# PSUM layout of the rank stage: a third bank for the match matmuls, with the spill-count and slot-transpose outputs put in one bank

A Trainium2 kernel in raw Bass, reviewed for correctness before it was run.

## The reference

~~~python
import numpy as np
import jax
import jax.numpy as jnp
def _softmax(x, axis=-1):
    return jax.nn.softmax(x, axis=axis)
def _gelu(x):
    return jax.nn.gelu(x, approximate=True)
def _silu(x):
    return jax.nn.silu(x)
def _sigmoid(x):
    return jax.nn.sigmoid(x)
def _layernorm(x, axis=-1, eps=1e-05):
    m = jnp.mean(x, axis=axis, keepdims=True)
    v = jnp.var(x, axis=axis, keepdims=True)
    return (x - m) / jnp.sqrt(v + eps)
def _scatter_add(tgt, idx, src, axis=0):
    return tgt.at[idx].add(src)
def _segment_sum(src, seg, n):
    return jax.ops.segment_sum(src, seg, n)
kernel_name = 'mk_gnn_preln_d2_gnn_r8_369c3f'
def setup_inputs(seed: int=0):
    np.random.seed(seed)
    _w = jnp.asarray
    def _rec_inputs():
        import jax
        import jax.numpy as jnp
        _gk = jax.random.key(seed)
        x = -0.0003713 + 1 * jax.random.normal(jax.random.fold_in(_gk, 1), (12500, 128), jnp.float32)
        src = jax.random.randint(jax.random.fold_in(_gk, 2), (200000,), 0, 12500, jnp.int32)
        dst = jax.random.randint(jax.random.fold_in(_gk, 3), (200000,), 0, 12500, jnp.int32)
        _o = jnp.argsort(dst, stable=True)
        src = src[_o]
        dst = dst[_o]
        edge_attr_32 = 0.000189758 + 1.00013 * jax.random.normal(jax.random.fold_in(_gk, 11), (200000, 32), jnp.float32)
        return (x, src, dst, edge_attr_32)
    x, src, dst, edge_attr_32 = _rec_inputs()
    def _L0_gnn_setup():
        import jax, jax.numpy as jnp
        import numpy as np
        N = 12500
        E = 200000
        H = 8
        C = 16
        DIM = 128
        EDGE_DIM = 32
        key = jax.random.key(seed)
        ks = jax.random.split(key, 7)
        s = 1.0 / np.sqrt(DIM)
        return {'x': jax.random.normal(ks[0], (N, DIM), dtype=jnp.float32), 'edge_index': jax.random.randint(ks[1], (2, E), 0, N, dtype=jnp.int32), 'edge_attr': jax.random.normal(ks[2], (E, EDGE_DIM), dtype=jnp.float32), 'Wq': jax.random.normal(ks[3], (H * C, DIM), dtype=jnp.float32) * s, 'Wk': jax.random.normal(ks[4], (H * C, DIM), dtype=jnp.float32) * s, 'Wv': jax.random.normal(ks[5], (H * C, DIM), dtype=jnp.float32) * s, 'We': jax.random.normal(ks[6], (H, EDGE_DIM), dtype=jnp.float32) * (1.0 / np.sqrt(EDGE_DIM))}
    _L0_gnn_all = _L0_gnn_setup()
    _L0_gnn_in = {k: v for k, v in _L0_gnn_all.items() if k in ('Wq', 'Wk', 'Wv', 'We')}
    del _L0_gnn_all
    def _L1_gnn_setup():
        import jax, jax.numpy as jnp
        import numpy as np
        N_NODES = 6250
        N_EDGES = 100000
        EPS = 1e-05
        def _gcn_norm(edge_index, num_nodes):
            loop = jnp.arange(num_nodes, dtype=edge_index.dtype)
            src = jnp.concatenate([edge_index[0], loop])
            dst = jnp.concatenate([edge_index[1], loop])
            deg = jax.ops.segment_sum(jnp.ones_like(dst, dtype=jnp.float32), dst, num_segments=num_nodes)
            dinv = jnp.where(deg > 0, jax.lax.rsqrt(deg), 0.0)
            norm = dinv[src] * dinv[dst]
            return (src, dst, norm)
        def _gcn_conv(x, W, b, src, dst, norm, num_nodes):
            h = x @ W
            msg = h[src] * norm[:, None]
            out = jax.ops.segment_sum(msg, dst, num_segments=num_nodes)
            return out + b
        def _batch_norm(x, gamma, beta):
            mean = jnp.mean(x, axis=0)
            var = jnp.mean((x - mean) ** 2, axis=0)
            return (x - mean) * jax.lax.rsqrt(var + EPS) * gamma + beta
        key = jax.random.key(seed)
        ks = jax.random.split(key, 16)
        s = 0.05
        return {'x': jax.random.uniform(ks[0], (N_NODES, 128), dtype=jnp.float32), 'edge_index': jax.random.randint(ks[1], (2, N_EDGES), 0, N_NODES, dtype=jnp.int32), 'W1': jax.random.normal(ks[2], (128, 256), dtype=jnp.float32) * s, 'b1': jnp.zeros((256,), jnp.float32), 'g1': jnp.ones((256,), jnp.float32), 'beta1': jnp.zeros((256,), jnp.float32), 'W2': jax.random.normal(ks[3], (256, 128), dtype=jnp.float32) * s, 'b2': jnp.zeros((128,), jnp.float32), 'g2': jnp.ones((128,), jnp.float32), 'beta2': jnp.zeros((128,), jnp.float32), 'W3': jax.random.normal(ks[4], (128, 128), dtype=jnp.float32) * s, 'b3': jnp.zeros((128,), jnp.float32), 'g3': jnp.ones((128,), jnp.float32), 'beta3': jnp.zeros((128,), jnp.float32)}
    _L1_gnn_all = _L1_gnn_setup()
    _L1_gnn_in = {k: v for k, v in _L1_gnn_all.items() if k in ('W1', 'b1', 'g1', 'beta1', 'W2', 'b2', 'g2', 'beta2', 'W3', 'b3', 'g3', 'beta3')}
    del _L1_gnn_all
    return {'x': x, 'src': src, 'dst': dst, 'edge_attr_32': edge_attr_32, 'L0_gnn_Wq': _L0_gnn_in['Wq'], 'L0_gnn_Wk': _L0_gnn_in['Wk'], 'L0_gnn_Wv': _L0_gnn_in['Wv'], 'L0_gnn_We': _L0_gnn_in['We'], 'L1_gnn_W1': _L1_gnn_in['W1'], 'L1_gnn_b1': _L1_gnn_in['b1'], 'L1_gnn_g1': _L1_gnn_in['g1'], 'L1_gnn_beta1': _L1_gnn_in['beta1'], 'L1_gnn_W2': _L1_gnn_in['W2'], 'L1_gnn_b2': _L1_gnn_in['b2'], 'L1_gnn_g2': _L1_gnn_in['g2'], 'L1_gnn_beta2': _L1_gnn_in['beta2'], 'L1_gnn_W3': _L1_gnn_in['W3'], 'L1_gnn_b3': _L1_gnn_in['b3'], 'L1_gnn_g3': _L1_gnn_in['g3'], 'L1_gnn_beta3': _L1_gnn_in['beta3']}
def reference(x, src, dst, edge_attr_32, L0_gnn_Wq, L0_gnn_Wk, L0_gnn_Wv, L0_gnn_We, L1_gnn_W1, L1_gnn_b1, L1_gnn_g1, L1_gnn_beta1, L1_gnn_W2, L1_gnn_b2, L1_gnn_g2, L1_gnn_beta2, L1_gnn_W3, L1_gnn_b3, L1_gnn_g3, L1_gnn_beta3):
    import jax
    import jax.numpy as jnp
    def _L0_gnn_ref(x, edge_index, edge_attr, Wq, Wk, Wv, We):
        import jax, jax.numpy as jnp
        import numpy as np
        N = 12500
        E = 200000
        H = 8
        C = 16
        DIM = 128
        EDGE_DIM = 32
        q = (x @ Wq.T).reshape(N, H, C)
        k = (x @ Wk.T).reshape(N, H, C)
        v = (x @ Wv.T).reshape(N, H, C)
        src, dst = (edge_index[0], edge_index[1])
        edge_bias = edge_attr @ We.T
        scores = jnp.einsum('ehc,ehc->eh', q[dst], k[src]) / np.sqrt(C) + edge_bias
        seg_max = jax.ops.segment_max(scores, dst, num_segments=N)
        ex = jnp.exp(scores - seg_max[dst])
        denom = jax.ops.segment_sum(ex, dst, num_segments=N)
        alpha = ex / denom[dst]
        msgs = v[src] * alpha[:, :, None]
        out = jax.ops.segment_sum(msgs, dst, num_segments=N)
        return out.reshape(N, H * C)
    def _L1_gnn_ref(x, edge_index, W1, b1, g1, beta1, W2, b2, g2, beta2, W3, b3, g3, beta3):
        import jax, jax.numpy as jnp
        import numpy as np
        N_NODES = 6250
        N_EDGES = 100000
        EPS = 1e-05
        def _gcn_norm(edge_index, num_nodes):
            loop = jnp.arange(num_nodes, dtype=edge_index.dtype)
            src = jnp.concatenate([edge_index[0], loop])
            dst = jnp.concatenate([edge_index[1], loop])
            deg = jax.ops.segment_sum(jnp.ones_like(dst, dtype=jnp.float32), dst, num_segments=num_nodes)
            dinv = jnp.where(deg > 0, jax.lax.rsqrt(deg), 0.0)
            norm = dinv[src] * dinv[dst]
            return (src, dst, norm)
        def _gcn_conv(x, W, b, src, dst, norm, num_nodes):
            h = x @ W
            msg = h[src] * norm[:, None]
            out = jax.ops.segment_sum(msg, dst, num_segments=num_nodes)
            return out + b
        def _batch_norm(x, gamma, beta):
            mean = jnp.mean(x, axis=0)
            var = jnp.mean((x - mean) ** 2, axis=0)
            return (x - mean) * jax.lax.rsqrt(var + EPS) * gamma + beta
        n = x.shape[0]
        src, dst, norm = _gcn_norm(edge_index, n)
        h = _gcn_conv(x, W1, b1, src, dst, norm, n)
        h = _batch_norm(jax.nn.relu(h), g1, beta1)
        h = _gcn_conv(h, W2, b2, src, dst, norm, n)
        h = _batch_norm(jax.nn.relu(h), g2, beta2)
        h = _gcn_conv(h, W3, b3, src, dst, norm, n)
        return _batch_norm(h, g3, beta3)
    edge_index = jnp.stack([src, dst])
    h = jnp.maximum(_layernorm(x, axis=-1), 0.0)
    x = x + _L0_gnn_ref(h, edge_index, edge_attr_32, L0_gnn_Wq, L0_gnn_Wk, L0_gnn_Wv, L0_gnn_We)
    h = jnp.maximum(_layernorm(x, axis=-1), 0.0)
    x = x + _L1_gnn_ref(h, edge_index, L1_gnn_W1, L1_gnn_b1, L1_gnn_g1, L1_gnn_beta1, L1_gnn_W2, L1_gnn_b2, L1_gnn_g2, L1_gnn_beta2, L1_gnn_W3, L1_gnn_b3, L1_gnn_g3, L1_gnn_beta3)
    return x
_drawn_inputs = setup_inputs
def setup_inputs(seed=0):
    import zlib
    import numpy as np
    out = dict(_drawn_inputs(seed))
    spreads = {'L1_gnn_b1': (0.0, 0.1),
     'L1_gnn_g1': (1.0, 0.2),
     'L1_gnn_beta1': (0.0, 0.1),
     'L1_gnn_b2': (0.0, 0.1),
     'L1_gnn_g2': (1.0, 0.2),
     'L1_gnn_beta2': (0.0, 0.272),
     'L1_gnn_b3': (0.0, 0.8),
     'L1_gnn_g3': (1.0, 0.2),
     'L1_gnn_beta3': (0.0, 0.1)}
    factors = {}
    for name, (base, spread) in spreads.items():
        noise = np.random.default_rng([zlib.crc32(name.encode()), seed]).standard_normal(out[name].shape)
        drawn = base * np.exp(spread * noise) if base else spread * noise
        out[name] = jnp.asarray(drawn.astype(out[name].dtype))
    for name, factor in factors.items():
        out[name] = (out[name] * factor).astype(out[name].dtype)
    return out
~~~

## The kernel before

This version passed the check below.

Parts that the change does not touch are left out, as marked.

~~~python
from contextlib import ExitStack
import concourse.bass as bass
from concourse import mybir
ALU = mybir.AluOpType
ACT = mybir.ActivationFunctionType
AX = mybir.AxisListType
F32 = mybir.dt.float32
BF16 = mybir.dt.bfloat16
I32 = mybir.dt.int32
U32 = mybir.dt.uint32
P = 128
W = 16
G = 4
J = 2
C = G * J
BLOCK = C * P
HEADS = 8
HC = 16
DIM = HEADS * HC
EDIM = 32
CH = 512
SENTINEL = 1 << 20
BIG = float(2 ** 100)
EPS = 1e-5
AUXD = 64
AUXROWS = 73
MSG = DIM + HEADS + 1
SLOTS = 4
SPAN_C = 28
SPAN = SPAN_C * P
CAP = 32
SLOT_C = 24
SPILL_C = 5
PLACE_C = SLOT_C + SPILL_C
TAIL_C = 4
WHOLE_C = SPAN_C + TAIL_C
GATHER_C = TAIL_C + SPILL_C
REST = 448
WIN = 240
TAIL_WIN = 64
FAR = 1 << 20
# ... lines 42 to 63 left out
class Step:
    def __init__(self, n, slot, nth, use, use_in_pass):
        self.n, self.slot, self.nth, self.use, self.use_in_pass = n, slot, nth, use, use_in_pass
    def freed(self, eng, sem, depth):
        if not (isinstance(self.n, int) and self.n < depth):
            eng.wait_ge(sem, self.nth - depth)
    def slot_freed(self, eng, sem, count):
        if not (isinstance(self.n, int) and self.use_in_pass == 0):
            eng.wait_ge(sem, (self.use - 1) * count)
def alone(eng):
    eng.nop(nofuse=True)
def steps(eng, total, slots, stages, pass_=None):
    most = max(lag for lag, _ in stages)
    first = 1 + -(-most // slots)
# ... lines 78 to 99 left out
def build(nc, sh, x, src_blocks, src_cols, src_rows, dst_nat, dst_spans, dst_cols, dst_groups, attr, wqkv, wet, w1, w2, w3, vecs,
          out):
    ctx = ExitStack()
    def dram(name, shape, dt=F32):
        return nc.dram_tensor(name, shape, dt, kind="Internal").ap()
    def sb(name, shape, dt=F32):
        return ctx.enter_context(nc.sbuf_tensor(name, shape, dt))
    with ctx:
# ... lines 108 to 132 left out
        with nc.sbuf_tensor("aux", [P, sh.NSW], F32) as aux, \
                nc.sbuf_tensor("rel0", [P, sh.RUNS], F32) as rel0, \
                nc.sbuf_tensor("off0", [P, sh.BLOCKS], F32) as off0, \
                nc.sbuf_tensor("base_i", [1, sh.RUNS], I32) as base_i, \
                nc.sbuf_tensor("first_f", [1, sh.BLOCKS], F32) as first_f, \
                nc.sbuf_tensor("first_i", [1, sh.BLOCKS], I32) as first_i, \
                nc.sbuf_tensor("passes_n", [1, 1], I32) as passes_n, \
                nc.sbuf_tensor("views_n", [P, 2], F32) as views_n, \
                nc.sbuf_tensor("mask_c", [P, C], F32) as mask_c, \
                nc.sbuf_tensor("iota_w", [P, W], F32) as iota_w, \
                nc.sbuf_tensor("iota_n", [P, P], F32) as iota_n:
# ... lines 144 to 148 left out
        with nc.sbuf_tensor("w1_sb", [P, 2, DIM], F32) as w1_sb, \
                nc.sbuf_tensor("w2_sb", [P, 2, DIM], F32) as w2_sb, \
                nc.sbuf_tensor("w3_sb", [P, DIM], F32) as w3_sb, \
                nc.sbuf_tensor("xs", [P, sh.TILES, 3 * DIM], BF16) as xs:
# ... lines 153 to 156 left out
def semaphores(nc, ctx):
# ... lines 158 to 162 left out
    def sem(name):
        made.append(nc.alloc_semaphore(name))
        return made[-1]
    return sem
def prepare(nc, sh, env):
# ... lines 168 to 170 left out
    with ExitStack() as c:
        def tile(name, shape, dt=F32):
            return c.enter_context(nc.sbuf_tensor(name, shape, dt))
# ... lines 174 to 239 left out
        def _(act):
            act.wait_ge(consts, 2)
            zero = env["zero_t"][:, 0:1].to_broadcast([P, sh.NSW])
            nc.scalar.activation(aux[:, :], zero, ACT.Copy).then_inc(zeroed, 1)
            nc.scalar.activation(state[:, :], zero, ACT.Copy).then_inc(zeroed, 1)
            act.wait_ge(zeroed, 2)
            nc.scalar.activation(aux[0:HEADS, :], low_t[:, 0:1].to_broadcast([HEADS, sh.NSW]), ACT.Copy
# ... lines 247 to 311 left out
def project(nc, sh, env):
    ident = env["ident"]
    with ExitStack() as c:
        def tile(name, shape, dt=F32):
            return c.enter_context(nc.sbuf_tensor("pj_" + name, shape, dt))
# ... lines 317 to 319 left out
        T = CH // P
# ... lines 321 to 331 left out
        h_ps = [c.enter_context(nc.psum_tensor(f"pj_hps{k}", [P, CH], F32)) for k in range(2)]
        p_ps = [c.enter_context(nc.psum_tensor(f"pj_pps{t}", [P, 512], F32)) for t in range(T)]
# ... lines 334 to 425 left out
        def _(act):
# ... lines 427 to 432 left out
            def relu(s):
                k, cw = s.slot, width(s.n)
                act.wait_ge(turned, s.nth)
                s.freed(act, projected[0], SLOTS)
                nc.scalar.activation(ht[:, k, 0:cw], h_ps[k % 2][:, 0:cw], ACT.Relu).then_inc(relud, 1)
            def split_out(s):
                k, t = s.slot, tiles(s)
# ... lines 440 to 442 left out
                for i in range(t):
                    act.wait_ge(projected[i], s.nth)
                    nc.scalar.activation(qs[:, k, i, :], p_ps[i][:, 0:DIM], ACT.Copy, scale=HC ** -0.5)
                    high = nc.scalar.activation(q3[:, k, i, 0, :], p_ps[i][:, 0:DIM], ACT.Copy, scale=HC ** -0.5)
                    nc.scalar.activation(kv[:, k, i, :], p_ps[i][:, DIM:3 * DIM], ACT.Copy).then_inc(read[i], 1)
                    if i == t - 1:
                        high.then_inc(q_sb, 1)
            steps(act, sh.CHUNKS, SLOTS, [(2, split_out), (1, relu), (0, root_var)])
def passes(eng, sh, env):
    n = eng.value_load(env["passes_n"][0:1, 0:1], min_val=1, max_val=sh.N)
    return eng.Fori(0, n)
def eng_loads(nc, eng, row, most):
    _, values = nc.values_load_multi_w_load_instructions(
        row, engines=[eng.engine], min_val=0, max_val=most,
# ... lines 457 to 483 left out
def attend(nc, sh, env):
    ident, state, aux = env["ident"], env["state"], env["aux"]
    with ExitStack() as c:
        def tile(name, shape, dt=F32):
            return c.enter_context(nc.sbuf_tensor("at_" + name, shape, dt))
        def psum(name):
            return c.enter_context(nc.psum_tensor("at_" + name, [P, 512], F32))
# ... lines 491 to 493 left out
        GAP = 3 * W
        HALF = HEADS // 2
# ... lines 496 to 568 left out
        MADE = 15
# ... lines 570 to 595 left out
        def _(pool):
# ... lines 597 to 614 left out
            nc.gpsimd.affine_select(out=sel_feat[:, :, :], in_=sel_feat[:, :, :], compare_op=ALU.not_equal, fill=1.0,
                                    base=0, pattern=[[0, HC], [-1, HEADS]], channel_multiplier=1).then_inc(made, 1)
            nc.gpsimd.tensor_copy(ident16[:, :], ident[:, :]).then_inc(made, 1)
            nc.gpsimd.tensor_scalar(identb[:, :], ident[:, :], BIG, None, ALU.mult).then_inc(made, 1)
            pool.wait_ge(made, MADE)
# ... lines 620 to 760 left out
        def _(pe):
            pe.wait_ge(made, MADE)
            pe.wait_ge(we_in, 16 * G)
            with passes(pe, sh, env) as w:
# ... lines 765 to 856 left out
                def turn_hot(s):
# ... lines 858 to 860 left out
                    alone(pe)
                    nc.tensor.matmul(hot_ps, hot[:, s.slot, :], ident16[:, :], start=True, stop=True).then_inc(hot_turned, 1)
                def turn_place(s):
                    pe.wait_ge(place_cast, s.nth)
# ... lines 865 to 881 left out
        def _(act):
            act.wait_ge(made, MADE)
            with passes(act, sh, env) as w:
# ... lines 885 to 890 left out
                def exp(s):
                    act.wait_ge(above_made, s.nth)
                    nc.scalar.activation(below[:, :], above[:, :], ACT.Relu, scale=-1.0).then_inc(below_made, 1)
                    act.wait_ge(below_made, s.nth)
                    s.freed(act, node_summed, 2)
# ... lines 896 to 898 left out
                def scale_exp(s):
                    act.wait_ge(m_read, 2 * s.nth)
                    nc.scalar.activation(fall[:, :], drop[:, :], ACT.Relu, scale=-1.0).then_inc(fall_made, 1)
                    act.wait_ge(fall_made, s.nth)
                    s.freed(act, scale_spread, 1)
# ... lines 904 to 909 left out
                def copy_max(s):
                    act.wait_ge(m_turned, s.nth)
                    s.freed(act, m_back, 1)
                    nc.scalar.activation(m_node[:, :], mt_ps, ACT.Copy).then_inc(m_copied, 1)
                def copy_scores(s):
                    act.wait_ge(sc_turned, s.nth)
                    s.freed(act, bc_made[1], 2)
                    nc.scalar.activation(sct[:, s.slot % 2, :], sct_ps, ACT.Copy).then_inc(sct_made, 1)
                def gain_exp(s):
                    act.wait_ge(short_made, s.nth)
                    nc.scalar.activation(less[:, :], short[:, :], ACT.Relu).then_inc(less_made, 1)
                    act.wait_ge(less_made, s.nth)
                    s.freed(act, nodes_made, 1)
                    nc.scalar.activation(gain[:, :], less[:, :], ACT.Exp, bias=env["zero_t"][:, :], scale=-1.0
                                         ).then_inc(gain_made, 1)
                def copy_hot(s):
                    k = s.slot
                    act.wait_ge(hot_turned, s.nth)
                    act.wait_ge(place_turned, s.nth)
                    nc.scalar.activation(hot_b[:, k, :], hot_ps, ACT.Copy).then_inc(hot_copied, 1)
                    nc.scalar.activation(hot_t[:, k, :], hot_ps, ACT.Copy).then_inc(hot_copied, 1)
                    nc.scalar.activation(miss_b[:, k, :], hot_ps, ACT.Identity, bias=env["neg1_t"][:, :]
                                         ).then_inc(hot_copied, 1)
                def cast_place(s):
                    act.wait_ge(place_made, s.nth)
                    nc.scalar.activation(place_b[:, s.slot, :], place[:, s.slot, :], ACT.Copy).then_inc(place_cast, 1)
                def widen_hot(s):
                    act.wait_ge(hot_made, s.nth)
# ... lines 938 to 941 left out
                def copy_place(s):
                    act.wait_ge(place_turned, s.nth)
                    nc.scalar.activation(place_t[:, s.slot, :], place_ps, ACT.Copy).then_inc(place_copied, 1)
                steps(act, sh.BLOCKS, SLOTS, [
                    (3, exp), (4, copy_count), (3, scale_exp), (3, copy_max), (2, copy_scores), (0, cast_place),
                    (3, gain_exp), (0, copy_hot), (0, copy_place), (0, widen_hot)], w)
def normalise(nc, sh, env):
    ident, state, aux = env["ident"], env["state"], env["aux"]
    with ExitStack() as c:
        def tile(name, shape, dt=F32):
            return c.enter_context(nc.sbuf_tensor("nm_" + name, shape, dt))
        def psum(name, shape, dt=F32):
            return [c.enter_context(nc.psum_tensor(f"nm_{name}{k}", shape, dt)) for k in range(2)]
# ... lines 955 to 957 left out
        T = CH // P
        R = HEADS + 1
# ... lines 960 to 987 left out
        def tiles(s):
            return width(s.n) // P
        def by_node(ps, t):
            return ps[:, 0:t * R].rearrange("p (t r) -> p t r", r=R)
        @block.sync
# ... lines 993 to 1120 left out
        def _(act):
            def copy_sums(s):
# ... lines 1123 to 1126 left out
                alone(act)
                nc.scalar.activation(dens[AUXD:AUXROWS, k, 0:cw], aux[AUXD:AUXROWS, cols], ACT.Copy
                                     ).then_inc(sums_made, 1)
                nc.scalar.activation(sums[:, k, 0:cw], state[:, cols], ACT.Copy).then_inc(sums_made, 1)
            def apply_norm(s):
                k, t = s.slot, tiles(s)
# ... lines 1133 to 1135 left out
                for i in range(t):
                    last = nc.scalar.activation(hn[:, k, i, :], x1[:, k, i, :], ACT.Relu, bias=shift[:, k, i:i + 1],
                                                scale=rstd[:, k, i:i + 1])
                last.then_inc(normed, 1)
# ... lines 1140 to 1150 left out
            def copy_dinv(s):
                act.wait_ge(d_turned, s.nth)
                s.slot_freed(act, dinv_out[s.slot], 16)
                nc.scalar.activation(dv[:, s.slot, 0:width(s.n)], di_ps[s.slot % 2][0:1, 0:width(s.n)], ACT.Copy
                                     ).then_inc(dinv_made, 1)
            def to_state(s):
                act.wait_ge(h_turned, s.nth)
                alone(act)
                nc.scalar.activation(state[:, bass.ds(s.n * CH, width(s.n))], ht_ps[s.slot % 2][:, 0:width(s.n)],
                                     ACT.Relu).then_inc(state_made, 1)
            steps(act, sh.CHUNKS, SLOTS, [(2, root_deg), (3, apply_norm), (0, copy_sums), (4, to_state), (3, copy_dinv), (2, root_var)])
def chunk_width(sh):
# ... lines 1163 to 1165 left out
def arrange(nc, sh, env):
    with ExitStack() as c:
        def tile(name, shape, dt=F32):
            return c.enter_context(nc.sbuf_tensor("ar_" + name, shape, dt))
        cols = sh.COLS
        kept = {
# ... lines 1172 to 1176 left out
            "left": tile("left", [P, cols]),
            "ident16": tile("ident16", [P, P], BF16),
            "iota_col": tile("iota_col", [P, P], BF16),
            "iota_chunk": tile("iota_chunk", [P, PLACE_C], BF16),
            "negi": tile("negi", [P, P], BF16),
            "later": tile("later", [P, P], BF16),
            "before": tile("before", [P, P], BF16),
        }
        survey(nc, sh, env, kept)
        rank(nc, sh, env, kept)
        remain(nc, sh, env, kept)
def survey(nc, sh, env, kept):
    with ExitStack() as c:
        def tile(name, shape, dt=F32):
            return c.enter_context(nc.sbuf_tensor("sv_" + name, shape, dt))
# ... lines 1192 to 1250 left out
        def _(pool):
# ... lines 1252 to 1258 left out
            nc.gpsimd.iota(kept["iota_chunk"][:, :], pattern=[[1, PLACE_C]], base=0, channel_multiplier=0,
                           allow_small_or_imprecise_dtypes=True)
            nc.gpsimd.tensor_scalar(kept["ident16"][:, :], ident[:, :], 1.0, None, ALU.mult)
            nc.gpsimd.tensor_scalar(kept["negi"][:, :], ident[:, :], -1024.0, None, ALU.mult)
            nc.gpsimd.memset(kept["later"][:, :], 1.0).then_inc(made, 1)
            nc.gpsimd.memset(kept["before"][:, :], 1.0).then_inc(made, 1)
            pool.wait_ge(made, 2)
            nc.gpsimd.affine_select(out=kept["later"][:, :], in_=kept["later"][:, :], compare_op=ALU.is_ge, fill=0.0,
                                    base=0, pattern=[[-1, P]], channel_multiplier=1)
            nc.gpsimd.affine_select(out=kept["before"][:, :], in_=kept["before"][:, :], compare_op=ALU.is_ge, fill=0.0,
                                    base=-1, pattern=[[1, P]], channel_multiplier=-1)
        @block.vector
        def _(dve):
# ... lines 1272 to 1293 left out
            nc.vector.tensor_scalar(kept["vals"][:, 1, :], lo_i[:, :], 1.0, None, ALU.add)
            nc.vector.tensor_scalar(kept["rbase"][:, :], hi_i[:, :], float(SLOT_C * P // CAP), 8192.0, ALU.is_ge,
                                    ALU.mult).then_inc(rbase_made, 1)
            dve.wait_ge(dst_in, 16)
# ... lines 1298 to 1324 left out
def rank(nc, sh, env, kept):
    with ExitStack() as c:
        def tile(name, shape, dt=F32):
            return c.enter_context(nc.sbuf_tensor("rk_" + name, shape, dt))
        def psum(name, n=None):
            made = [c.enter_context(nc.psum_tensor(f"rk_{name}{k}", [P, 512], F32)) for k in range(n or 1)]
# ... lines 1331 to 1334 left out
        BATCH = 4
        BATCHES = SPAN_C // BATCH
        PAY = 2 * PLACE_C + SPILL_C
# ... lines 1338 to 1346 left out
        queue = tile("queue", [P, SPAN_C + 1])
        iota_x = tile("iota_x", [P, P, SPAN_C], BF16)
        spill_n = tile("spill_n", [P, 1], BF16)
        ahead = tile("ahead", [P, 1])
        place = tile("place", [P, SPAN_C])
        over = tile("over", [P, SPAN_C])
        diff = tile("diff", [P, SPAN_C])
        slot = tile("slot", [P, SPAN_C])
        slot_i = tile("slot_i", [P, SPAN_C], I32)
        chunk_i = tile("chunk_i", [P, SPAN_C], I32)
        line_i = tile("line_i", [P, SPAN_C], I32)
        chunk_f = tile("chunk_f", [P, SPAN_C], BF16)
        line_f = tile("line_f", [P, 2, SPAN_C], BF16)
        ohc = tile("ohc", [P, PLACE_C, SPAN_C], BF16)
        ohw = tile("ohw", [P, 2, P, SPAN_C], BF16)
        pay = tile("pay", [P, 2, PAY, SPAN_C], BF16)
        placed = tile("placed", [P, 2, PAY])
        lo_b = tile("lo_b", [P, 2, SLOT_C], BF16)
        spill_f = tile("spill_f", [P, SPILL_C])
        spill_i = tile("spill_i", [P, 2, SPILL_C], U32)
        slots_b = tile("slots_b", [SLOT_C, 2, P], BF16)
        t_ps = psum("t", 2)
        r_ps = psum("r", 2)
        o_ps = psum("o")
        p_ps = psum("p", 2)
        s_ps = psum("s")
        ident16 = kept["ident16"]
        hi_in = [sem(f"hi_in{k}") for k in range(2)]
        node_out = [sem(f"node_out{k}") for k in range(2)]
        spill_out = [sem(f"spill_out{k}") for k in range(2)]
        slot_out = [sem(f"slot_out{k}") for k in range(2)]
        padded, oht_made, half_made, ranked = sem("padded"), sem("oht_made"), sem("half_made"), sem("ranked")
        halved = [sem(f"halved{k}") for k in range(6)]
        t_made = [sem(f"t_made{k}") for k in range(BATCHES)]
        tm_made = [sem(f"tm_made{k}") for k in range(BATCHES)]
        (rr_made, fits_made, spill_made, spilled, ahead_made, ahead_in, place_made, over_made, diff_made, cut_made,
         slot_made, chosen, int_made, chunk_cut, line_cut, chunk_cast, line_cast, ohc_made, ohw_made, pay_made, put,
         placed_made, lo_made, idx_made, idx_done, turned, slots_made) = (sem(s) for s in (
             "rr_made", "fits_made", "spill_made", "spilled", "ahead_made", "ahead_in", "place_made", "over_made",
             "diff_made", "cut_made", "slot_made", "chosen", "int_made", "chunk_cut", "line_cut", "chunk_cast", "line_cast",
             "ohc_made", "ohw_made", "pay_made", "put", "placed_made", "lo_made", "idx_made", "idx_done", "turned",
             "slots_made"))
        queued = sem("queued")
        block = c.enter_context(nc.Block())
        def here(s):
            return bass.ds(s.n * WHOLE_C, SPAN_C)
        @block.sync
        def _(sp):
            def load(s):
                s.freed(sp, oht_made, 2)
                alone(sp)
                sp.dma_start(hi_bc[:, s.slot, :], env["hi_tab"][bass.ds(s.n * WHOLE_C * P, SPAN)].unsqueeze(0)
                             .to_broadcast([P, SPAN])).then_inc(hi_in[s.slot], 16)
            def store(s):
                k = s.slot
                sp.wait_ge(placed_made, s.nth)
                alone(sp)
                sp.dma_start(env["node_tab"][bass.ds(s.n, 1), :, :].squeeze(0), placed[:, k, 0:PLACE_C]
                             ).then_inc(node_out[k], 16)
                sp.wait_ge(idx_done, s.nth)
                alone(sp)
                sp.dma_start(env["spill_tab"][bass.ds(s.n, 1), :, :].squeeze(0), spill_i[:, k, :]
                             ).then_inc(spill_out[k], 16)
                sp.wait_ge(slots_made, s.nth)
                alone(sp)
                sp.dma_start(env["slot_tab"][bass.ds(s.n, 1), :, :].squeeze(0), slots_b[:, k, :]
                             ).then_inc(slot_out[k], 16)
            steps(sp, sh.SPANS, 2, [(0, load), (4, store)])
# ... lines 1415 to 1427 left out
        def _(dve):
# ... lines 1429 to 1467 left out
            def spill_total(s):
                dve.wait_ge(queued, s.nth)
                s.freed(dve, ahead_made, 1)
                nc.vector.tensor_copy(spill_n[:, :], queue[:, SPAN_C:SPAN_C + 1]).then_inc(spilled, 1)
            def order_spill(s):
                dve.wait_ge(ahead_in, s.nth)
                nc.vector.tensor_scalar(over[:, :], queue[:, 0:SPAN_C], ahead[:, 0:1],
                                        float(SLOT_C * P), ALU.add, ALU.add).then_inc(over_made, 1)
            def differ(s):
                dve.wait_ge(over_made, s.nth)
# ... lines 1478 to 1509 left out
            def load_pay(s):
# ... lines 1511 to 1514 left out
                nc.vector.tensor_tensor(pay[:, k, 0:2 * PLACE_C, :].rearrange("p (v m) c -> p v m c", v=2),
                                        ohc[:, :, :].unsqueeze(1).to_broadcast([P, 2, PLACE_C, SPAN_C]),
                                        kept["vals"][:, :, here(s)].unsqueeze(2).to_broadcast(
                                            [P, 2, PLACE_C, SPAN_C]), ALU.mult).then_inc(pay_made, 1)
                nc.vector.tensor_tensor(pay[:, k, 2 * PLACE_C:PAY, :], ohc[:, SLOT_C:PLACE_C, :],
                                        kept["hi1"][:, here(s)].unsqueeze(1).to_broadcast([P, SPILL_C, SPAN_C]),
                                        ALU.mult).then_inc(pay_made, 1)
            def line_hot(q):
                def go(s):
                    if q == 0:
                        dve.wait_ge(line_cast, s.nth)
                        s.freed(dve, put, 2)
                    at = slice(q * P // 4, (q + 1) * P // 4)
                    op = nc.vector.tensor_tensor(ohw[:, s.slot, at, :], line_f[:, s.slot, :].unsqueeze(1).to_broadcast(
                        [P, P // 4, SPAN_C]), iota_x[:, at, :], ALU.is_equal)
                    if q == 3:
                        op.then_inc(ohw_made, 1)
                return go
            def spill_rows(s):
                dve.wait_ge(placed_made, s.nth)
                s.freed(dve, idx_done, 1)
                nc.vector.scalar_tensor_tensor(spill_f[:, :], placed[:, s.slot, 2 * PLACE_C:PAY], float(P),
                                               placed[:, s.slot, PLACE_C + SLOT_C:2 * PLACE_C], ALU.mult, ALU.add
                                               ).then_inc(idx_made, 1)
                dve.wait_ge(idx_made, s.nth)
                s.slot_freed(dve, spill_out[s.slot], 16)
                nc.vector.tensor_scalar(spill_i[:, s.slot, :], spill_f[:, :], 0.0, None, ALU.max).then_inc(idx_done, 1)
            steps(dve, sh.SPANS, 2, [
                (1, take_rank), (0, tile_hot), (1, test), (2, line_hot(0)), (1, spill), (0, halve(0)), (1, run_up),
                (0, halve(1)), (1, spill_total), (0, halve(2)), (2, line_hot(1)), (0, halve(3)), (0, halve(4)),
                (1, order_spill), (0, halve(5)), (1, differ), (0, count), (1, cut), (3, spill_rows), (1, choose),
                (2, line_hot(2)), (1, refuse), (2, line_hot(3)), (1, to_int), (1, split), (1, to_float),
                (1, chunk_hot), (1, load_pay)])
        @block.tensor
        def _(pe):
            def match(b):
                def go(s):
                    if b == 0:
                        pe.wait_ge(oht_made, s.nth)
                    ps = t_ps[(BATCHES * s.slot + b) % 2]
                    s.freed(pe, tm_made[b - 2 + BATCHES], 1) if b < 2 else pe.wait_ge(tm_made[b - 2], s.nth)
                    nc.tensor.matmul(ps[:, :].rearrange("p (c e) -> p c e", e=P), kept["negi"][:, :],
                                     kept["later"][:, :].unsqueeze(1).to_broadcast([P, BATCH, P]), start=True,
                                     stop=False, skip_group_check=True)
                    for i in range(BATCH):
                        v = oht[:, s.slot, (BATCH * b + i) * P:(BATCH * b + i + 1) * P]
                        last = nc.tensor.matmul(ps[:, i * P:(i + 1) * P], v, v, start=False, stop=i == BATCH - 1,
                                                skip_group_check=True)
                    last.then_inc(t_made[b], 1)
                return go
            def add_ranks(s):
                pe.wait_ge(half_made, s.nth)
                s.freed(pe, rr_made, 2)
                for b in range(BATCHES):
                    pe.wait_ge(tm_made[b], s.nth)
                    for ch in range(BATCH * b, BATCH * (b + 1)):
                        nc.tensor.matmul(r_ps[s.slot][:, ch:ch + 1], oht[:, s.slot, ch * P:(ch + 1) * P],
                                         before_c[:, s.slot, ch:ch + 1], start=True, stop=False,
                                         skip_group_check=True)
                        last = nc.tensor.matmul(r_ps[s.slot][:, ch:ch + 1], tm[:, s.slot, ch, :], ones, start=False,
                                                stop=True, skip_group_check=True)
                last.then_inc(ranked, 1)
            def count_ahead(s):
                pe.wait_ge(spilled, s.nth)
                s.freed(pe, ahead_in, 1)
                nc.tensor.matmul(o_ps[:, 0:1], kept["before"][:, :], spill_n[:, :], start=True, stop=True
                                 ).then_inc(ahead_made, 1)
            def put_down(s):
                k = s.slot
                pe.wait_ge(ohw_made, s.nth)
                pe.wait_ge(pay_made, 2 * s.nth)
                s.freed(pe, lo_made, 2)
                for ch in range(SPAN_C):
                    last = nc.tensor.matmul(p_ps[k][:, 0:PAY], ohw[:, k, :, ch], pay[:, k, :, ch], start=ch == 0,
                                            stop=ch == SPAN_C - 1)
                last.then_inc(put, 1)
            def turn(s):
                pe.wait_ge(lo_made, s.nth)
                s.freed(pe, slots_made, 1)
                nc.tensor.matmul(s_ps[0:SLOT_C, 0:P], lo_b[:, s.slot, :], ident16[:, :], start=True, stop=True
                                 ).then_inc(turned, 1)
            ones = kept["later"][:, 0:1]
            steps(pe, sh.SPANS, 2, [(0, match(0)), (0, match(1)), (0, match(2)), (1, count_ahead), (0, match(3)),
                                    (3, turn), (0, match(4)), (0, match(5)), (0, match(6)), (0, add_ranks),
                                    (2, put_down)])
        @block.scalar
        def _(act):
            def keep_earlier(b):
                def go(s):
                    act.wait_ge(t_made[b], s.nth)
                    if b == 0:
                        s.freed(act, ranked, 2)
                    nc.scalar.activation(tm[:, s.slot, BATCH * b:BATCH * (b + 1), :].rearrange("p c e -> p (c e)"),
                                         t_ps[(BATCHES * s.slot + b) % 2][:, :], ACT.Relu).then_inc(tm_made[b], 1)
                return go
            def copy_ahead(s):
                act.wait_ge(ahead_made, s.nth)
                s.freed(act, over_made, 1)
                nc.scalar.activation(ahead[:, :], o_ps[:, 0:1], ACT.Copy).then_inc(ahead_in, 1)
            def copy_placed(s):
                k = s.slot
                act.wait_ge(put, s.nth)
                s.slot_freed(act, node_out[k], 16)
                s.freed(act, idx_done, 2)
                s.freed(act, turned, 2)
                nc.scalar.activation(placed[:, k, :], p_ps[k][:, 0:PAY], ACT.Identity, bias=env["neg1_t"][:, :]
                                     ).then_inc(placed_made, 1)
                nc.scalar.activation(lo_b[:, k, :], p_ps[k][:, PLACE_C:PLACE_C + SLOT_C], ACT.Identity,
                                     bias=env["neg1_t"][:, :]).then_inc(lo_made, 1)
            def copy_slots(s):
                act.wait_ge(turned, s.nth)
                s.slot_freed(act, slot_out[s.slot], 16)
                nc.scalar.activation(slots_b[:, s.slot, :], s_ps[0:SLOT_C, 0:P], ACT.Copy).then_inc(slots_made, 1)
            steps(act, sh.SPANS, 2, [(3, copy_placed), (0, keep_earlier(0)), (0, keep_earlier(1)),
                                     (0, keep_earlier(2)), (1, copy_ahead), (0, keep_earlier(3)), (3, copy_slots),
                                     (0, keep_earlier(4)), (0, keep_earlier(5)), (0, keep_earlier(6))])
def remain(nc, sh, env, kept):
    with ExitStack() as c:
        def tile(name, shape, dt=F32):
            return c.enter_context(nc.sbuf_tensor("rm_" + name, shape, dt))
        cols = sh.COLS
        real = tile("real", [P, cols])
        most = tile("most", [P, 1])
        top = tile("top", [1, 1])
        top1 = tile("top1", [1, 1])
        top_i = tile("top_i", [1, 1], I32)
        win_i = tile("win_i", [1, 1], I32)
        turned = c.enter_context(nc.psum_tensor("rm_turned", [P, P], F32))
        new = semaphores(nc, c)
        left_out, real_made, most_made, most_turned, top_made, cut, cast, counted, done = (
            new("rm_" + s) for s in ("left_out", "real_made", "most_made", "most_turned", "top_made", "cut", "cast",
                                     "counted", "done"))
        block = c.enter_context(nc.Block())
        @block.sync
# ... lines 1649 to 1675 left out
def aggregate(nc, sh, layer, env):
    state, xs = env["state"], env["xs"]
    with ExitStack() as c:
        def tile(name, shape, dt=F32):
            return c.enter_context(nc.sbuf_tensor(f"ag{layer}_{name}", shape, dt))
# ... lines 1681 to 1683 left out
        PAIRS = SLOT_C // 2
        THIRD = SLOT_C * P // 3
        PER_THIRD = PAIRS // 3
        BY_DVE = (1, 4, 7, 10)
        PARTS = 4
        PART = -(-PLACE_C // PARTS)
        LAG = 2
        table = env["g_tabs"][layer]
        pick = tile("pick", [P, 2, SLOT_C * P], BF16)
        node = tile("node", [P, 2, PLACE_C + TAIL_C])
        idx = tile("idx", [P, 2, GATHER_C], U32)
# ... lines 1695 to 1707 left out
        pair_ps = [c.enter_context(nc.psum_tensor(f"ag{layer}_pair{k}", [P, 2, 512], F32)) for k in range(3)]
        sum_ps = [c.enter_context(nc.psum_tensor(f"ag{layer}_sum{k}", [P, 512], F32)) for k in range(2)]
# ... lines 1710 to 1724 left out
        units = sh.COLS
        def late_windows(eng):
            n = eng.value_load(env["left_n"][0:1, 0:1], min_val=1, max_val=sh.NSW // P)
            return eng.Fori(0, n)
        def late_units(eng):
            n = eng.value_load(env["left_n"][0:1, 1:2], min_val=1, max_val=units)
            return eng.Fori(0, n)
        def tail(s):
            return bass.ds(s.n * WHOLE_C + SPAN_C, TAIL_C)
        @block.sync
        def _(sp):
# ... lines 1736 to 1741 left out
            def load(s):
# ... lines 1743 to 1752 left out
                sp.dma_start(pick[:, k, :], env["slot_tab"][bass.ds(s.n, 1), :, :].rearrange("s c w -> s (c w)")
                             .to_broadcast([P, SLOT_C * P])).then_inc(slots_in[k], 16)
                s.freed(sp, hot_made[PARTS - 1], 2)
                alone(sp)
# ... lines 1757 to 1804 left out
        def _(dve):
            def take(j):
                def go(s):
                    k, at = s.slot, slice(j * THIRD, (j + 1) * THIRD)
                    if j == 0:
                        dve.wait_ge(slots_in[k], 16 * s.use)
                    nc.vector.tensor_scalar(pick[:, k, at], pick[:, k, at], env["iota_p"][:, 0:1], None,
                                            ALU.is_equal).then_inc(pick_made[j], 1)
                return go
# ... lines 1814 to 1880 left out
        def _(pe):
            def rows(p):
                def go(s):
# ... lines 1884 to 1889 left out
                    for ch in (2 * p, 2 * p + 1):
                        for j in range(P // CAP):
                            at = slice(j * CAP, (j + 1) * CAP)
                            last = nc.tensor.matmul(pair_ps[p % 3][at, ch % 2, 0:3 * DIM],
                                                    pick[:, k, ch * P + j * CAP:ch * P + (j + 1) * CAP],
                                                    xs[:, (P // CAP) * ch + j, :], start=True, stop=True,
# ... lines 1896 to 1960 left out
def transform(nc, sh, layer, env):
    ident, state, xs, vec = env["ident"], env["state"], env["xs"], env["vec_t"]
    w1, w2, w3 = env["weights"]
    with ExitStack() as c:
        def tile(name, shape, dt=F32):
            return c.enter_context(nc.sbuf_tensor(f"tr{layer}_{name}", shape, dt))
# ... lines 1967 to 1969 left out
        T = CH // P
# ... lines 1971 to 1990 left out
        z_ps = [[c.enter_context(nc.psum_tensor(f"tr{layer}_z{k}{h}", [P, CH], F32)) for h in range(2)]
                for k in range(2)] if layer == 0 else None
        o_ps, row_ps = ([c.enter_context(nc.psum_tensor(f"tr{layer}_{name}{k}", [P, CH], F32)) for k in range(2)]
# ... lines 1994 to 2119 left out
        def _(pe):
            def before(freed_by, made):
                def run(s):
                    cw = width(s.n)
# ... lines 2124 to 2169 left out
        def _(act):
            def nonlinear(made_by, made, used_by):
                def run(s):
# ... lines 2173 to 2176 left out
                    for h in range(halves):
                        src = z_ps[k % 2][h][:, 0:cw] if layer == 0 else state[:, cols_of(s)]
                        to = r[:, k, h, 0:cw] if layer == 0 else state[:, cols_of(s)]
                        nc.scalar.activation(to, src, act_fn, bias=vec[:, at + h:at + h + 1]).then_inc(made, 1)
                return run
            def high(s):
# ... lines 2183 to 2185 left out
                nc.scalar.activation(rows_at(s, 0), row_ps[k % 2][:, 0:cw].rearrange("p (t d) -> p t d", d=DIM),
                                     ACT.Copy).then_inc(split[0], 1)
            def middle(s):
                k, cw = s.slot, width(s.n)
                act.wait_ge(rested, s.nth)
                alone(act)
                nc.scalar.activation(rows_at(s, 1), rest[:, k, 0:cw // P, :], ACT.Copy).then_inc(split[1], 1)
            def copy_state(s):
                act.wait_ge(g_made, s.nth)
# ... lines 2195 to 2215 left out
def kernel(**inputs):
# ... lines 2217 to 2252 left out
    args = [nc.dram_tensor(k, v.shape, mybir.dt.from_np(v.dtype), kind="ExternalInput").ap()
            for k, v in arrays.items()]
    out = nc.dram_tensor("out", (sh.NS, DIM), F32, kind="ExternalOutput").ap()
# ... lines 2256 to 2259 left out
~~~

## The change

The rank stage gives the match products a third PSUM bank, so that the tensor engine can run further ahead of the scalar engine's Relu copies. To stay within eight banks, the one-column spill prefix `o_ps` and the 128-column slot transpose `s_ps` become disjoint column ranges of one bank, `os_ps`. Because seven batches per span do not divide by three, `match_freed` works out which earlier batch last used a bank and waits for that batch's copy.

~~~diff
--- before.py
+++ after.py
@@ -1364,13 +1364,13 @@
         lo_b = tile("lo_b", [P, 2, SLOT_C], BF16)
         spill_f = tile("spill_f", [P, SPILL_C])
         spill_i = tile("spill_i", [P, 2, SPILL_C], U32)
         slots_b = tile("slots_b", [SLOT_C, 2, P], BF16)
-        t_ps = psum("t", 2)
+        t_ps = psum("t", 3)
         r_ps = psum("r", 2)
-        o_ps = psum("o")
         p_ps = psum("p", 2)
-        s_ps = psum("s")
+        os_ps = psum("os")
+        o_ps, s_ps = os_ps[:, P:P + 1], os_ps[:, 0:P]
         ident16 = kept["ident16"]
         hi_in = [sem(f"hi_in{k}") for k in range(2)]
         node_out = [sem(f"node_out{k}") for k in range(2)]
         spill_out = [sem(f"spill_out{k}") for k in range(2)]
@@ -1389,8 +1389,18 @@
         queued = sem("queued")
         block = c.enter_context(nc.Block())
         def here(s):
             return bass.ds(s.n * WHOLE_C, SPAN_C)
+        def match_ps(s, b):
+            return t_ps[(BATCHES * s.slot + b) % 3]
+        def match_freed(eng, s, b):
+            at = BATCHES * s.slot + b
+            back = next(d for d in range(1, 2 * BATCHES) if (at - d) % (2 * BATCHES) % 3 == at % 3)
+            spans = -((b - back) // BATCHES)
+            if spans:
+                s.freed(eng, tm_made[(b - back) % BATCHES], spans)
+            else:
+                eng.wait_ge(tm_made[b - back], s.nth)
         @block.sync
         def _(sp):
             def load(s):
                 s.freed(sp, oht_made, 2)
@@ -1550,10 +1560,10 @@
             def match(b):
                 def go(s):
                     if b == 0:
                         pe.wait_ge(oht_made, s.nth)
-                    ps = t_ps[(BATCHES * s.slot + b) % 2]
-                    s.freed(pe, tm_made[b - 2 + BATCHES], 1) if b < 2 else pe.wait_ge(tm_made[b - 2], s.nth)
+                    ps = match_ps(s, b)
+                    match_freed(pe, s, b)
                     nc.tensor.matmul(ps[:, :].rearrange("p (c e) -> p c e", e=P), kept["negi"][:, :],
                                      kept["later"][:, :].unsqueeze(1).to_broadcast([P, BATCH, P]), start=True,
                                      stop=False, skip_group_check=True)
                     for i in range(BATCH):
@@ -1576,9 +1586,9 @@
                 last.then_inc(ranked, 1)
             def count_ahead(s):
                 pe.wait_ge(spilled, s.nth)
                 s.freed(pe, ahead_in, 1)
-                nc.tensor.matmul(o_ps[:, 0:1], kept["before"][:, :], spill_n[:, :], start=True, stop=True
+                nc.tensor.matmul(o_ps, kept["before"][:, :], spill_n[:, :], start=True, stop=True
                                  ).then_inc(ahead_made, 1)
             def put_down(s):
                 k = s.slot
                 pe.wait_ge(ohw_made, s.nth)
@@ -1590,9 +1600,9 @@
                 last.then_inc(put, 1)
             def turn(s):
                 pe.wait_ge(lo_made, s.nth)
                 s.freed(pe, slots_made, 1)
-                nc.tensor.matmul(s_ps[0:SLOT_C, 0:P], lo_b[:, s.slot, :], ident16[:, :], start=True, stop=True
+                nc.tensor.matmul(s_ps[0:SLOT_C, :], lo_b[:, s.slot, :], ident16[:, :], start=True, stop=True
                                  ).then_inc(turned, 1)
             ones = kept["later"][:, 0:1]
             steps(pe, sh.SPANS, 2, [(0, match(0)), (0, match(1)), (0, match(2)), (1, count_ahead), (0, match(3)),
                                     (3, turn), (0, match(4)), (0, match(5)), (0, match(6)), (0, add_ranks),
@@ -1604,14 +1614,14 @@
                     act.wait_ge(t_made[b], s.nth)
                     if b == 0:
                         s.freed(act, ranked, 2)
                     nc.scalar.activation(tm[:, s.slot, BATCH * b:BATCH * (b + 1), :].rearrange("p c e -> p (c e)"),
-                                         t_ps[(BATCHES * s.slot + b) % 2][:, :], ACT.Relu).then_inc(tm_made[b], 1)
+                                         match_ps(s, b)[:, :], ACT.Relu).then_inc(tm_made[b], 1)
                 return go
             def copy_ahead(s):
                 act.wait_ge(ahead_made, s.nth)
                 s.freed(act, over_made, 1)
-                nc.scalar.activation(ahead[:, :], o_ps[:, 0:1], ACT.Copy).then_inc(ahead_in, 1)
+                nc.scalar.activation(ahead[:, :], o_ps, ACT.Copy).then_inc(ahead_in, 1)
             def copy_placed(s):
                 k = s.slot
                 act.wait_ge(put, s.nth)
                 s.slot_freed(act, node_out[k], 16)
@@ -1623,9 +1633,9 @@
                                      bias=env["neg1_t"][:, :]).then_inc(lo_made, 1)
             def copy_slots(s):
                 act.wait_ge(turned, s.nth)
                 s.slot_freed(act, slot_out[s.slot], 16)
-                nc.scalar.activation(slots_b[:, s.slot, :], s_ps[0:SLOT_C, 0:P], ACT.Copy).then_inc(slots_made, 1)
+                nc.scalar.activation(slots_b[:, s.slot, :], s_ps[0:SLOT_C, :], ACT.Copy).then_inc(slots_made, 1)
             steps(act, sh.SPANS, 2, [(3, copy_placed), (0, keep_earlier(0)), (0, keep_earlier(1)),
                                      (0, keep_earlier(2)), (1, copy_ahead), (0, keep_earlier(3)), (3, copy_slots),
                                      (0, keep_earlier(4)), (0, keep_earlier(5)), (0, keep_earlier(6))])
 def remain(nc, sh, env, kept):
~~~

## The check

The check is the build for the chip, then a run in the instruction-level simulator with its race detector on. The run must end, and the outputs must be finite and agree with the reference within bounds. The ways it can end:

A. it passes
B. a data race: two accesses to the same memory (SBUF, PSUM or DRAM) that nothing orders, a PSUM bank conflict among them
C. a semaphore race: a wait that different increments can meet, or an increment or clear that is not ordered with a wait and can change what the wait sees
D. deadlock or hang: instructions wait on each other for ever, whether the build finds the cycle, the simulator stops, or the run times out
E. NaN or inf turns up in an output or on the way
F. wrong values: finite, but they differ from the reference by more than the check allows
G. a read of memory that was never written or still holds another tile's data, or an access out of bounds
H. the build refuses the kernel: no space, an operand or instruction that the hardware rules do not allow, or a check of the builder such as low-precision accumulation
I. the chip stops the program with an error

## The review, before the run

**Bank count.** Before, 2 + 2 + 1 + 2 + 1 = 8. After, t 3, r 2, p 2, os 1 = 8. Space is fine.

**The t ring.** The position is `BATCHES * s.slot + b`, 0 to 13, and the bank is position % 3.
- Slot 0 uses banks 0 1 2 0 1 2 0. Slot 1 uses 1 2 0 1 2 0 1.
- Positions 0, 1 and 2 must look back to 12, 13 and 11. The `next(...)` gives 2, 2 and 5, so the waits are `tm_made[5]`, `[6]` and `[4]` of the previous span.
- Positions 7, 8 and 9 look back 3, to `tm_made[4]`, `[5]` and `[6]` of the previous span.
- For b >= 3 in either slot, back is 3 and the wait is `tm_made[b-3]` at `s.nth`.
- Only span 0's first three batches skip the wait, on unused banks.

Reader and writer both use `match_ps`, so they agree on the bank. This is closed.

**Counts and deadlock.** Each `tm_made[b]` and `t_made[b]` still gets one increment per span from one engine. `add_ranks` still waits for all seven `tm_made` before the next span's `match(0)`, so `t_made` cannot run a span ahead of its wait. The new waits ask for older work than the old ones, so no cycle is added.

**Shapes and accumulation.** `o_ps` is [128, 1] and `s_ps[0:SLOT_C, :]` is [24, 128], as before. Both matmuls have `start=True, stop=True`, and nothing accumulates across the two groups. A start clears written bits over the bank but leaves the data, so values survive.

**The shared bank `os_ps`.** Two PE writers (`count_ahead`, `turn`) and two ACT readers (`copy_ahead`, `copy_slots`) now meet in one bank. All four touch partitions 0 to 23, hence quadrant 0. The Trainium skill's PSUM page says two engines on the same bank and quadrant collide even at disjoint columns, a PE write against an ACT read included. Column separation therefore does not help; each cross pair needs a semaphore order.

*`count_ahead(i)` against `copy_slots(i-3)`.* `count_ahead(i)` runs in PE trip i+1, after `add_ranks(i)` waited for `tm_made[4..6]` of span i. ACT makes those after `copy_slots(i-3)` in trip i. Ordered.

*`turn(i-3)` against `copy_ahead(i-1)`.* Both are in trip i.
- PE order is match(0), (1), (2), `count_ahead(i-1)`, match(3), `turn(i-3)`.
- ACT order is `copy_placed(i-3)`, keep 0, 1, 2, `copy_ahead(i-1)`, keep 3, `copy_slots(i-3)`.
- `turn` waits `lo_made`, which `copy_placed(i-3)` raises at the start of ACT's trip, and `slots_made` for span i-4, from the trip before.
- match(3) waits only `tm_made[0]` of span i, also before `copy_ahead`.
- In the other direction, `copy_ahead` waits `ahead_made`, raised by PE before `turn`, and an older `over_made` from DVE.
- `ahead_in(i-1)` is not awaited by PE until `count_ahead(i)`, one trip later.

No path joins the two in either direction. From trip 3, with `turn(0)` and `copy_ahead(2)`, PE may write columns 0 to 127 while ACT reads column 128 of the same bank. Before the change these were separate banks, so `freed(pe, slots_made, 1)` and `freed(pe, ahead_in, 1)` were sufficient. Each still guards only its own half.

In `attend`, `copy_hot` waits `place_turned` although it reads only `hot_ps`. That looks like the guard for a shared bank, and this stage has no such guard.

The least trusted place is `turn`, which lacks a wait for `ahead_in` of the span two ahead of its own. The remaining doubt is whether the detector judges PSUM by bank and by order, or only by overlapping bytes or simulated times. match(3) lies between the two PE writes, so in time `turn` may often miss the short read.

Chances: A 0.19, B 0.73, C 0.02, D 0.02, E 0.005, F 0.015, G 0.005, H 0.01, I 0.005.

Forecast: B

## The result

The version failed with a data race.

~~~text
PsumBankConflict: PSUM bank conflict (core 0): Activation READ(rk_os0) and the earlier PE WRITE(rk_os0) both use PSUM bank 7, partitions 0-31, and nothing orders them: the earlier instruction is PE instruction #8753 and engine Activation is only synchronized with PE instructions through #8747. Two engines may not access one 2048-byte PSUM bank within the same 32-partition quadrant at the same time, reads included and whether or not their bytes overlap (here partitions 0-23 on PE and 0-127 on Activation): the bank is one single-ported RAM per partition and the hardware does not arbitrate. On trn2 the NEFF runs to completion and NRT reports TRAINIUM_NC_ERROR_TYPE_PSUM_COLLISION (NRT_EXEC_COMPLETED_WITH_ERR, code 1004), a colliding read can return corrupted data and a colliding Activation or DVE write is mostly dropped; measured for every pairing of a PE write, an Activation read or write and a DVE read or write in one block, clean across quadrants and across banks. Order the two with a semaphore wait, or put them on different banks. (neuron-cc's scheduler fences such pairs, in a pass concourse does not run; Tile serializes the accesses to each PSUM bank.)
Prior Instruction I-8495 :  PE Matmult wait:S[rk_lo_made]>=1 out=[dt.float32@rk_os0_set:[[512, 24], [1, 128]]] in=[dt.bfloat16@ar_ident16_set:[[128, 128], [1, 128]], dt.bfloat16@rk_lo_b_set:[[48, 128], [1, 24]]] start_tensor_calc=True stop_tensor_calc=True tile_size=(128, 32) tile_position=(0, 0)  update:S[rk_turned]++1
Current Instruction I-9348 : ACT Activation wait:S[rk_over_made]>=2 out=[dt.float32@rk_ahead_set:[[1, 128], [1, 1]]] in=[dt.float32@rk_os0_set+128:[[512, 128], [1, 1]], 0, 1, 0] func=ActivationFunctionType.Copy  update:S[rk_ahead_in]++1
~~~

## Why

**The fault.** `os_ps = psum("os")` and `o_ps, s_ps = os_ps[:, P:P + 1], os_ps[:, 0:P]` put two PSUM outputs that used to have a bank each into one bank. Their columns are disjoint, but the tool treats the bank as one single-ported RAM per partition. `turn` writes partitions 0-23 and `copy_ahead` reads 0-127, so both touch quadrant 0. The waits around them still belong to the old layout: `s.freed(pe, slots_made, 1)` was placed for the transpose columns and `s.freed(pe, ahead_in, 1)` for the spill column, and neither puts the `copy_ahead` of the same trip before `turn`.

**Which two accesses.** The PE matmul waits for `rk_lo_made` >= 1. In `turn` that value is `s.nth`, so it is the first span, index 0. The Activation waits for `rk_over_made` >= 2. In `copy_ahead` that is `nth - 1`, so `nth` is 3 and the span index is 2. `turn` has lag 3 and `copy_ahead` has lag 1, so both fall in trip 3, counting from 0. This takes the first number of each stage as its lag in trips, since most of `steps` is not shown.

**What orders them.** In that trip PE issues match(0), match(1), match(2), `count_ahead` of span 2, match(3), then `turn` of span 0. ACT issues `copy_placed` of span 0, three `keep_earlier` steps, `copy_ahead` of span 2, then `keep_earlier(3)`.

- From PE to ACT: `act.wait_ge(ahead_made, s.nth)` covers PE up to the `count_ahead` matmul. match(3) is five matmuls, one plus `BATCH` of four. The message says ACT is synchronised through #8747 and the conflicting write is #8753. Five matmuls fit exactly between the two if the waits ride on the matmuls.
- From ACT to PE: `turn` waits for `lo_made`, raised by `copy_placed` before `copy_ahead`. match(3) waits for `tm_made[0]`, also raised before it. `ahead_in` of span 2 is not awaited by PE until the next `count_ahead`.

Neither direction is closed, so PE may write the bank while ACT reads it.

**The other cross pair is ordered.** `count_ahead` of span i follows `add_ranks` of span i. That waits for `tm_made[4]` to `tm_made[6]`, which ACT makes after `copy_slots` of span i-3. The next one, `copy_slots` of span i-2, waits for `turned` from a `turn` that PE issues after `count_ahead` of span i.

**A repair (not run).** No repair is shown. The two accesses need an order in one direction or the other; here PE is made to see the current `ahead_in` before `turn` writes. A stage of lag 1 placed between `(0, match(3))` and `(3, turn)`, doing only `pe.wait_ge(ahead_in, s.nth)`, would add that edge. It follows the span indices of `count_ahead`, so it asks for nothing beyond the last span. Written inside `turn` as `s.nth + 2`, the wait would never be met for the last two spans, because `ahead_in` ends at the span count.

Moving `turn` after match(6) orders it in trips where match runs, through `tm_made[3]`. It does not order it in trip `SPANS`, where no match runs but `copy_ahead` of the last span does. Moving `s_ps` to other partitions of the bank cannot help, because `copy_ahead` reads all four quadrants.

Such a wait cures the cause, since it orders the two accesses. It also makes PE wait there for ACT.

**Unrelated lines.** `match_ps`, `match_freed` and the third `t` bank are not in the conflict, except that the third bank uses the space that forced the sharing.

**Not settled.** The report names this conflict only. It does not show that the rest of the change passes, nor that the repair is free of a cycle through the DVE steps left out above.

## On a chip

Yes, if the two accesses overlap in time: the Trainium skill's page "PSUM — Partial Sum Buffer" says a TensorE write against a ScalarE read of one bank and quadrant raises `PSUM_COLLISION` (status 1004) even at disjoint columns, and that colliding reads mostly get wrong data. Here the read fills `ahead`, which feeds the spill positions. How often the short read would meet the write on a chip is not shown.

## The review in hindsight

The review was right. The deciding step was listing both PE writers and both ACT readers of `os_ps` and asking for a semaphore path for each cross pair instead of each half. That gave "with `turn(0)` and `copy_ahead(2)`", which are the two instructions in the report. The doubt it kept, whether the detector judges by bank and order or by bytes and times, is settled in favour of bank and order.

One small flaw remains. It said "The new waits ask for older work than the old ones", but positions 0 and 1 look back 2, exactly as before; for the conclusion that no cycle is added it is enough that none asks for newer work. Its "a wait for `ahead_in` of the span two ahead of its own" names the missing order correctly; written as code it would have to skip the last two spans, which have no such span, or the wait would hang.

## What to carry to other kernels

When two PSUM outputs are merged into one bank to free space, list every writer and reader of the bank and find a semaphore path for each pair on different engines that shares a 32-partition quadrant. Disjoint columns do not separate them, and the existing release waits were placed for the pairs that shared a buffer before, so they may miss the new ones. In a software pipeline, check the pairs that belong to different spans but fall in the same trip, and check any added wait in the trips at both ends of the loop.
